# Regrouping the block-transposed query tiles (0 and 1 instead of 1 and 3) and their round trip through DRAM

A Trainium2 kernel in raw Bass, reviewed for correctness before it was run.

## The reference

~~~python
import numpy as np
import jax
import jax.numpy as jnp
def _softmax(x, axis=-1):
    return jax.nn.softmax(x, axis=axis)
def _gelu(x):
    return jax.nn.gelu(x, approximate=True)
def _silu(x):
    return jax.nn.silu(x)
def _sigmoid(x):
    return jax.nn.sigmoid(x)
def _layernorm(x, axis=-1, eps=1e-05):
    m = jnp.mean(x, axis=axis, keepdims=True)
    v = jnp.var(x, axis=axis, keepdims=True)
    return (x - m) / jnp.sqrt(v + eps)
def _scatter_add(tgt, idx, src, axis=0):
    return tgt.at[idx].add(src)
def _segment_sum(src, seg, n):
    return jax.ops.segment_sum(src, seg, n)
kernel_name = 'mk_xattn_ffn_d1_seqx_r4_0ca18f'
def setup_inputs(seed: int=0):
    np.random.seed(seed)
    _w = jnp.asarray
    def _rec_inputs():
        import jax
        import jax.numpy as jnp
        _rk = jax.random.key(seed)
        x = -0.0003929 + 0.9999 * jax.random.normal(jax.random.fold_in(_rk, 1), (16, 128, 1024), jnp.float32)
        _lenS = 128 - jax.random.randint(jax.random.fold_in(_rk, 7), (16,), 0, max(1, 128 // 4) + 1, jnp.int32)
        _lenS2 = 128 - jax.random.randint(jax.random.fold_in(_rk, 8), (16,), 0, max(1, 128 // 4) + 1, jnp.int32)
        _ctx_4096P = jax.random.normal(jax.random.fold_in(_rk, 11), (16, 16, 1024), jnp.float32)
        _ctx_4096c = jax.random.dirichlet(jax.random.fold_in(_rk, 511), 0.3 * jnp.ones((16,), jnp.float32), (16, 128))
        _ctx_4096t = jnp.einsum('bsk,bkd->bsd', _ctx_4096c, _ctx_4096P)
        _ctx_4096t = _ctx_4096t * jax.lax.rsqrt(jnp.mean(jnp.square(_ctx_4096t)) + 1e-12) * 0.953939
        ctx_4096 = 2.81802e-05 + 1.00001 * (_ctx_4096t + 0.3 * jax.random.normal(jax.random.fold_in(_rk, 611), (16, 128, 1024), jnp.float32))
        return (x, ctx_4096)
    x, ctx_4096 = _rec_inputs()
    def _L0_xattn_setup():
        import jax, jax.numpy as jnp
        import numpy as np
        DIM = 128
        HEADS = 8
        DIM_HEAD = 64
        HIDDEN = HEADS * DIM_HEAD
        SCALE = DIM_HEAD ** (-0.5)
        key = jax.random.key(seed)
        ks = jax.random.split(key, 9)
        b, n = (8, 1024)
        std = 1.0 / np.sqrt(DIM)
        return {'q': jax.random.normal(ks[0], (b, DIM, n), jnp.float32), 'k': jax.random.normal(ks[1], (b, DIM, n), jnp.float32), 'v': jax.random.normal(ks[2], (b, DIM, n), jnp.float32), 'Wq': jax.random.normal(ks[3], (HIDDEN, DIM), jnp.float32) * std, 'Wk': jax.random.normal(ks[4], (HIDDEN, DIM), jnp.float32) * std, 'Wv': jax.random.normal(ks[5], (HIDDEN, DIM), jnp.float32) * std, 'Wo': jax.random.normal(ks[6], (DIM, HIDDEN), jnp.float32) * (1.0 / np.sqrt(HIDDEN)), 'bo': jax.random.normal(ks[7], (DIM,), jnp.float32) * 0.01, 'g': jnp.ones((1, DIM, 1), jnp.float32)}
    _L0_xattn_all = _L0_xattn_setup()
    _L0_xattn_in = {k: v for k, v in _L0_xattn_all.items() if k in ('Wq', 'Wk', 'Wv', 'Wo', 'bo', 'g')}
    del _L0_xattn_all
    def _L0_ffn_setup():
        import jax, jax.numpy as jnp
        import numpy as np
        HID, BOT, RDIM, NSLOT, K, VB = (1024, 64, 48, 256, 8, 64)
        TAU_LOW, TAU_HIGH, EARLY_EXIT = (0.5, 2.0, 0.05)
        def _uncertainty(h, Wu1, bu1, Wu2, bu2):
            var = jnp.var(h, axis=-1)
            log_var = jnp.log1p(var)
            norm_var = log_var / (jnp.mean(log_var) + 1e-06)
            learned = (jax.nn.gelu(h @ Wu1.T + bu1) @ Wu2.T + bu2)[..., 0]
            return jnp.clip(norm_var * 0.5 + jax.nn.sigmoid(learned) * 2.5, 0.0, 5.0)
        key = jax.random.key(seed)
        ks = jax.random.split(key, 12)
        B, S = (2, 512)
        return {'hidden_states': jax.random.normal(ks[0], (B, S, HID), dtype=jnp.float32), 'Wq': jax.random.normal(ks[1], (BOT, HID), dtype=jnp.float32) / np.sqrt(HID), 'Wr': jax.random.normal(ks[2], (RDIM, BOT), dtype=jnp.float32) / np.sqrt(BOT), 'aux_keys': jax.random.normal(ks[3], (NSLOT, BOT), dtype=jnp.float32) * 0.01, 'aux_values': jax.random.normal(ks[4], (NSLOT, HID), dtype=jnp.float32) * 0.02, 'Wvd': jax.random.normal(ks[5], (VB, HID), dtype=jnp.float32) * 0.1 / np.sqrt(HID), 'Wvu': jax.random.normal(ks[6], (HID, VB), dtype=jnp.float32) * 0.1 / np.sqrt(VB), 'Wu1': jax.random.normal(ks[7], (HID // 4, HID), dtype=jnp.float32) / np.sqrt(HID), 'bu1': jnp.zeros((HID // 4,), dtype=jnp.float32), 'Wu2': jax.random.normal(ks[8], (1, HID // 4), dtype=jnp.float32) * 0.01, 'bu2': jnp.zeros((1,), dtype=jnp.float32), 'gate_w1': jnp.float32(0.5), 'gate_bias': jnp.float32(-1.0), 'log_rel': jnp.zeros((NSLOT,), dtype=jnp.float32)}
    _L0_ffn_all = _L0_ffn_setup()
    _L0_ffn_in = {k: v for k, v in _L0_ffn_all.items() if k in ('Wq', 'Wr', 'aux_keys', 'aux_values', 'Wvd', 'Wvu', 'Wu1', 'bu1', 'Wu2', 'bu2', 'gate_w1', 'gate_bias', 'log_rel')}
    del _L0_ffn_all
    return {'x': x, 'ctx_4096': ctx_4096, 'L0_xattn_Wq': _L0_xattn_in['Wq'], 'L0_xattn_Wk': _L0_xattn_in['Wk'], 'L0_xattn_Wv': _L0_xattn_in['Wv'], 'L0_xattn_Wo': _L0_xattn_in['Wo'], 'L0_xattn_bo': _L0_xattn_in['bo'], 'L0_xattn_g': _L0_xattn_in['g'], 'L0_ffn_Wq': _L0_ffn_in['Wq'], 'L0_ffn_Wr': _L0_ffn_in['Wr'], 'L0_ffn_aux_keys': _L0_ffn_in['aux_keys'], 'L0_ffn_aux_values': _L0_ffn_in['aux_values'], 'L0_ffn_Wvd': _L0_ffn_in['Wvd'], 'L0_ffn_Wvu': _L0_ffn_in['Wvu'], 'L0_ffn_Wu1': _L0_ffn_in['Wu1'], 'L0_ffn_bu1': _L0_ffn_in['bu1'], 'L0_ffn_Wu2': _L0_ffn_in['Wu2'], 'L0_ffn_bu2': _L0_ffn_in['bu2'], 'L0_ffn_gate_w1': _L0_ffn_in['gate_w1'], 'L0_ffn_gate_bias': _L0_ffn_in['gate_bias'], 'L0_ffn_log_rel': _L0_ffn_in['log_rel']}
def reference(x, ctx_4096, L0_xattn_Wq, L0_xattn_Wk, L0_xattn_Wv, L0_xattn_Wo, L0_xattn_bo, L0_xattn_g, L0_ffn_Wq, L0_ffn_Wr, L0_ffn_aux_keys, L0_ffn_aux_values, L0_ffn_Wvd, L0_ffn_Wvu, L0_ffn_Wu1, L0_ffn_bu1, L0_ffn_Wu2, L0_ffn_bu2, L0_ffn_gate_w1, L0_ffn_gate_bias, L0_ffn_log_rel):
    import jax
    import jax.numpy as jnp
    def _L0_xattn_ref(q, k, v, Wq, Wk, Wv, Wo, bo, g):
        import jax, jax.numpy as jnp
        import numpy as np
        DIM = 128
        HEADS = 8
        DIM_HEAD = 64
        HIDDEN = HEADS * DIM_HEAD
        SCALE = DIM_HEAD ** (-0.5)
        b = q.shape[0]
        qh = jnp.einsum('bcn,oc->bon', q, Wq).reshape(b, HEADS, DIM_HEAD, -1)
        kh = jnp.einsum('bcn,oc->bon', k, Wk).reshape(b, HEADS, DIM_HEAD, -1)
        vh = jnp.einsum('bcn,oc->bon', v, Wv).reshape(b, HEADS, DIM_HEAD, -1)
        qh = jax.nn.softmax(qh, axis=-2) * SCALE
        kh = jax.nn.softmax(kh, axis=-1)
        context = jnp.einsum('bhdn,bhen->bhde', kh, vh)
        out = jnp.einsum('bhde,bhdn->bhen', context, qh)
        out = out.reshape(b, HIDDEN, -1)
        out = jnp.einsum('bcn,oc->bon', out, Wo) + bo[None, :, None]
        norm = jnp.maximum(jnp.sqrt(jnp.sum(out * out, axis=1, keepdims=True)), 1e-12)
        return out / norm * g * np.sqrt(DIM)
    def _L0_ffn_ref(hidden_states, Wq, Wr, aux_keys, aux_values, Wvd, Wvu, Wu1, bu1, Wu2, bu2, gate_w1, gate_bias, log_rel):
        import jax, jax.numpy as jnp
        import numpy as np
        HID, BOT, RDIM, NSLOT, K, VB = (1024, 64, 48, 256, 8, 64)
        TAU_LOW, TAU_HIGH, EARLY_EXIT = (0.5, 2.0, 0.05)
        def _uncertainty(h, Wu1, bu1, Wu2, bu2):
            var = jnp.var(h, axis=-1)
            log_var = jnp.log1p(var)
            norm_var = log_var / (jnp.mean(log_var) + 1e-06)
            learned = (jax.nn.gelu(h @ Wu1.T + bu1) @ Wu2.T + bu2)[..., 0]
            return jnp.clip(norm_var * 0.5 + jax.nn.sigmoid(learned) * 2.5, 0.0, 5.0)
        query = hidden_states @ Wq.T
        rq = query @ Wr.T
        rk = aux_keys @ Wr.T
        router_scores = jnp.einsum('bsr,nr->bsn', rq, rk) / np.sqrt(RDIM) + log_rel
        top_scores, top_idx = jax.lax.top_k(router_scores, K)
        sel_keys = aux_keys[top_idx]
        attn = jnp.einsum('bsd,bskd->bsk', query, sel_keys) / np.sqrt(BOT) + log_rel[top_idx]
        w = jax.nn.softmax(attn, axis=-1)
        sel_vals = aux_values[top_idx]
        aux_out = jnp.einsum('bsk,bskh->bsh', w, sel_vals)
        aux_out = aux_out @ Wvd.T @ Wvu.T
        u = _uncertainty(hidden_states, Wu1, bu1, Wu2, bu2)
        u_norm = jnp.clip((u - TAU_LOW) / (TAU_HIGH - TAU_LOW), 0.0, 1.0)
        gate = jax.nn.sigmoid(gate_w1 * u_norm + gate_bias)
        gate = jnp.where(gate < EARLY_EXIT, 0.0, gate)
        return hidden_states + gate[..., None] * aux_out
    x = x + _L0_xattn_ref(_layernorm(x, axis=-1), ctx_4096, ctx_4096, L0_xattn_Wq, L0_xattn_Wk, L0_xattn_Wv, L0_xattn_Wo, L0_xattn_bo, L0_xattn_g)
    x = x + _L0_ffn_ref(_layernorm(x, axis=-1), L0_ffn_Wq, L0_ffn_Wr, L0_ffn_aux_keys, L0_ffn_aux_values, L0_ffn_Wvd, L0_ffn_Wvu, L0_ffn_Wu1, L0_ffn_bu1, L0_ffn_Wu2, L0_ffn_bu2, L0_ffn_gate_w1, L0_ffn_gate_bias, L0_ffn_log_rel)
    return x
_drawn_inputs = setup_inputs
def setup_inputs(seed=0):
    import zlib
    import numpy as np
    out = dict(_drawn_inputs(seed))
    spreads = {'L0_xattn_g': (1.0, 0.2), 'L0_ffn_bu1': (0.0, 2.0), 'L0_ffn_log_rel': (0.0, 2.0)}
    factors = {'L0_ffn_Wq': 64.0,
     'L0_ffn_Wr': 64.0,
     'L0_ffn_aux_keys': 63.089,
     'L0_ffn_aux_values': 62.484,
     'L0_ffn_Wvd': 62.958,
     'L0_ffn_Wvu': 62.297,
     'L0_ffn_Wu1': 64.0,
     'L0_ffn_Wu2': 64.0}
    for name, (base, spread) in spreads.items():
        noise = np.random.default_rng([zlib.crc32(name.encode()), seed]).standard_normal(out[name].shape)
        drawn = base * np.exp(spread * noise) if base else spread * noise
        out[name] = jnp.asarray(drawn.astype(out[name].dtype))
    for name, factor in factors.items():
        out[name] = (out[name] * factor).astype(out[name].dtype)
    return out
~~~

## The kernel before

This version passed the check below.

Parts that the change does not touch are left out, as marked.

~~~python
import concourse.bass as bass
from concourse import mybir
from contextlib import ExitStack
F32 = mybir.dt.float32
F32R = mybir.dt.float32r
ALU = mybir.AluOpType
ACT = mybir.ActivationFunctionType
AX = mybir.AxisListType.X
P = 128
B = 16
C = 128
N = 1024
H, DH = 8, 64
HD = H * DH
T = HD // P
J = N // P
HALF = N // 2
PAIR = 2 * H
EARLY = 8
YB = 4
BY_VECTOR = 4
BLK = 32
QUAD = P // BLK
MOVED = 16 * QUAD * QUAD
BY_BLOCKS = (1, 3)
BY_PE = tuple(i for i in range(4) if i not in BY_BLOCKS)
RESIDUAL_BY_VECTOR = B - 3
LN_EPS = 1e-5
NORM_FLOOR = 1e-24
BOT, RDIM, NSLOT, TOPK, VB = 64, 48, 256, 8, 64
UH = N // 4
UQ = UH + BOT
NEG = -3.0e38
TAU_LOW, TAU_HIGH, EARLY_EXIT = 0.5, 2.0, 0.05
def wait(engine, sem, value):
    if value > 0:
        engine.wait_ge(sem, value)
def place(h):
    return (h % 2) * (H // 2) + h // 2
def turned_by_pe(b, i):
    return len(BY_PE) * b + sum(t <= i for t in BY_PE)
def attention_ffn_kernel(nc, x, ctx_rows, ctx_cols, WqT_raw, WkT_raw, Wv_rows, WoT_rows, bo_row, g_col, Wuq_cols,
                         Wvd_cols, values_cols, WvuT_raw, keysT_raw, WrT_raw, Wr_raw, bu1_row, Wu2_row, bu2_row,
                         gate_w_row, gate_b_row, log_rel_row, identity, out):
    ctx = ExitStack()
    with ctx:
        def sb(name, shape, dt=F32, scope=ctx):
            return scope.enter_context(nc.sbuf_tensor(name, shape, dt))
        def sem(name):
            return ctx.enter_context(nc.semaphore(name))
        X = sb("x_all", [P, B, N])
# ... lines 52 to 58 left out
        VV = sb("VV", [P, NSLOT // P, P])
        scoreB = sb("scoreB", [P, 2 * NSLOT])
        q_hd = sb("q_hd", [P, 4, N])
        qs_sb = sb("qs_sb", [P, 2, N])
        qt = sb("qt", [P, len(BY_BLOCKS), N])
        junk = sb("junk", [P, 4, C])
        mt_sb = sb("mt_sb", [P, 2, T, C])
# ... lines 66 to 81 left out
        osum = sb("osum", [P, 2])
        nm2 = sb("nm2", [P, 2])
        ssq = sb("ssq", [P, 1])
        ve = sb("ve", [P, 1])
        ve2 = sb("ve2", [P, 1])
        l2c = sb("l2c", [P, J])
        rstd = sb("rstd", [P, 1])
        nb = sb("nb", [P, 1])
        mr = sb("mr", [P, 1])
        mr2 = sb("mr2", [P, 1])
        att = ExitStack()
        ctx_in = sb("ctx_in", [P, N], scope=att)
        ctx_hi = sb("ctx_hi", [P, 2, N], F32R, att)
        ctx_lo = sb("ctx_lo", [P, 2, N], F32R, att)
        WkT = [sb(f"WkT{s}", [P, HD], F32R, att) for s in ("_hi", "_lo")]
        ek = sb("ek", [P, 2, N], scope=att)
        kt = sb("kt", [P, T, N], scope=att)
        xn_hi = sb("xn_hi", [P, 2, N], F32R, att)
        xn_lo = sb("xn_lo", [P, 2, N], F32R, att)
        WqT = [sb(f"WqT{s}", [P, HD], F32R, att) for s in ("_hi", "_lo")]
        ekT = sb("ekT", [P, T, QUAD, J * BLK], scope=att)
        ctxT = sb("ctxT", [P, 2, J, C], scope=att)
        g_sb = sb("g_sb", [P, HD], scope=att)
        U = sb("U", [P, H, C], scope=att)
        att.close()
        q_turned = nc.dram_tensor("q_turned", (2, len(BY_BLOCKS), P, QUAD, 2 * T * BLK), F32, kind="Internal").ap()
        stage = q_hd[:, :, :].rearrange("p t n -> p (t n)")
        WqT_in, WkT_in = stage[:, 0:HD], stage[:, HD:2 * HD]
        Wv_in = stage[:, 2 * HD:3 * HD].rearrange("p (t c) -> p t c", t=T)
        WoT_in = stage[:, 3 * HD:4 * HD].rearrange("p (t c) -> p t c", t=T)
        stage2 = X[:, B - 4:, :].rearrange("p b n -> p (b n)")
        valuesT = stage2[:, 0:2 * N].rearrange("p (j s) -> p j s", j=J)
        WvdT = stage2[:, 2 * N:2 * N + HD].rearrange("p (j d) -> p j d", j=J)
        keysT = stage2[0:BOT, 2 * N + HD:2 * N + HD + NSLOT]
        WrT = stage2[0:BOT, 3 * N:3 * N + RDIM]
        Wr_in = stage2[0:RDIM, 3 * N + 64:3 * N + 64 + BOT]
        rkT = stage2[0:RDIM, 3 * N + 256:3 * N + 256 + NSLOT]
        ffn = ExitStack()
        Wuq_in = sb("Wuq_in", [P, J, UQ], scope=ffn)
        WuqT = [sb(f"WuqT{s}", [P, J, UQ], F32R, ffn) for s in ("_hi", "_lo")]
        q_rows = sb("q_rows", [P, B, P], scope=ffn)
        hbuf = sb("hbuf", [P, 2, N], scope=ffn)
        bu1 = sb("bu1", [P, UH], scope=ffn)
        hT = [sb(f"hT{s}", [P, 2, J, C], F32R, ffn) for s in ("_hi", "_lo")]
        Wu2 = sb("Wu2", [P, UH], scope=ffn)
        units = sb("units", [P, 2, UH], scope=ffn)
        query = sb("query", [P, B, C], scope=ffn)
        WvuT_in = sb("WvuT_in", [P, N], scope=ffn)
        WvuT_hi = sb("WvuT_hi", [P, N], F32R, ffn)
        WvuT_lo = sb("WvuT_lo", [P, N], F32R, ffn)
        bu2 = sb("bu2", [P, 1], scope=ffn)
# ... lines 133 to 156 left out
        ffn.close()
        y_out = q_hd
        def ps(name, shape):
            return ctx.enter_context(nc.psum_tensor(name, shape, F32))
        q_slot = ps("q_slot", [P, N])
        k_slot = ps("k_slot", [P, N])
        turn = ps("turn", [P, N])
        gm = ps("gm", [P, HALF])
        ob = ps("ob", [P, HALF])
# ... lines 166 to 168 left out
        def unit_psum(b):
            return gm if b < EARLY else turn[:, b % 2 * HALF:(b % 2 + 1) * HALF]
        def early_step(b, i):
            return 4 * (b - B - 1) + i
        small = [gm[:, :], ob[:, :]]
        w_psum = turn[:, 0:NSLOT]
        z_psum = turn[:, HALF:HALF + C]
        def score_psum(b):
            return k_slot[:, b * HALF:(b + 1) * HALF] if b < 2 else small[b % 2]
# ... lines 178 to 201 left out
        consts = sem("consts")
        k_weights = sem("k_weights")
        q_weights = sem("q_weights")
        gs_done = sem("gs_done")
        u_prod = sem("u_prod")
        u_done = sem("u_done")
        vv_prod = sem("vv_prod")
# ... lines 209 to 222 left out
        x_split = sem("x_split")
        ctx_hi_done = sem("ctx_hi_done")
        ctx_lo_done = sem("ctx_lo_done")
        k_prod = sem("k_prod")
        k_max = sem("k_max")
        k_exp = sem("k_exp")
        k_T = sem("k_T")
        k_moved = [sem(f"k_moved{k}") for k in range(2)]
        k_moved_first = [sem(f"k_moved_first{k}") for k in range(2)]
        krec_done = sem("krec_done")
        g_prod = sem("g_prod")
        g_copied = sem("g_copied")
        m_prod = sem("m_prod")
        mt_copied = sem("mt_copied")
        mt_biased = sem("mt_biased")
        q_prod = sem("q_prod")
        q_max = sem("q_max")
        q_sub = sem("q_sub")
        q_exp = sem("q_exp")
        q_sum = sem("q_sum")
        q_rec = sem("q_rec")
        q_mul = sem("q_mul")
        q_T = sem("q_T")
        q_copied = sem("q_copied")
        q_blocks = sem("q_blocks")
        q_written = [sem(f"q_written{i}") for i in BY_BLOCKS]
        q_back = [sem(f"q_back{i}") for i in BY_BLOCKS]
        o_back = sem("o_back")
        mean2_done = sem("mean2_done")
        nm2_done = sem("nm2_done")
        ssq_done = sem("ssq_done")
        o_prod = sem("o_prod")
        o_copied = sem("o_copied")
        bo_halved = sem("bo_halved")
        l2_sum = sem("l2_sum")
        l2_clamped = sem("l2_clamped")
        rn_pow = sem("rn_pow")
        o_scaled = sem("o_scaled")
        o_T = sem("o_T")
        x1_done = sem("x1_done")
        stats2 = sem("stats2")
        mv2_done = sem("mv2_done")
        ve2_done = sem("ve2_done")
        rstd2_done = sem("rstd2_done")
        mr2_done = sem("mr2_done")
        one_rstd2_done = sem("one_rstd2_done")
        nb2_done = sem("nb2_done")
        wuq_hi = sem("wuq_hi")
        wuq_lo = sem("wuq_lo")
        query_ones = sem("query_ones")
        half3_done = sem("half3_done")
        varh_step = sem("varh_step")
# ... lines 275 to 315 left out
        PERIODS = B + 3
        TABLES, FFN_DMAS = 3, 5
        def has(b):
            return 0 <= b < B
        def moved(b):
            return MOVED * b - MOVED // 2 if b else 0
        @block.sync
        def _(sp):
            def load_ctx(b):
                wait(sp, ctx_hi_done, b)
                wait(sp, ctx_lo_done, b)
                sp.dma_start(ctx_in[:, :], ctx_rows[b]).then_inc(ctx_loaded, 16)
            def load_ctxT(b):
                wait(sp, g_prod, 2 * (b - 1))
                sp.dma_start(ctxT[:, b % 2, :, :], ctx_cols[b]).then_inc(ctxT_in[b % 2], 16)
            def load_x(b):
                sp.dma_start(X[:, b, :], x[b]).then_inc(x_in[b % 2], 16)
            def move_k(b, half):
                sp.wait_ge(k_T, 4 * b + 2 * half + 2)
                wait(sp, g_prod, 2 * (b - 1) + half + 1)
                for q in range(QUAD):
                    for a in range(QUAD // 2 if b == 0 else QUAD):
                        sp.dma_start(ekT[q * BLK:(q + 1) * BLK, 2 * half:2 * half + 2, a, :],
                                     kt[a * BLK:(a + 1) * BLK, 2 * half:2 * half + 2,
                                        q * J * BLK:(q + 1) * J * BLK]).then_inc(k_moved[half], 16)
            def q_out(b, i):
                n = BY_BLOCKS.index(i)
                sp.wait_ge(q_blocks, len(BY_BLOCKS) * b + n + 1)
                wait(sp, q_back[n], 16 * QUAD * (b - 1))
                sp.dma_start(q_turned[b % 2, n].rearrange("p q x -> p (q x)"), qt[:, n, :]).then_inc(q_written[n], 16)
            def q_in(b, i):
                n = BY_BLOCKS.index(i)
                sp.wait_ge(q_written[n], 16 * (b + 1))
                wait(sp, o_prod, 4 * (b - 1) + i + 1)
                for q in range(QUAD):
                    sp.dma_start(q_hd[q * BLK:(q + 1) * BLK, i, :].rearrange("r (a x) -> r a x", a=QUAD),
                                 q_turned[b % 2, n, :, q, :].rearrange("(a r) x -> r a x", a=QUAD)).then_inc(q_back[n], 16)
            def ffn_tables():
                for half in range(2):
                    sp.wait_ge(k_moved[half], moved(B))
                sp.dma_start(bu1[:, :], bu1_row.broadcast_to([P, UH])).then_inc(ffn_in, 16)
                sp.wait_ge(q_prod, 4 * B)
                sp.wait_ge(g_prod, 2 * B)
                sp.wait_ge(m_prod, B)
                for src, dst in ((Wu2_row.broadcast_to([P, UH]), Wu2[:, :]),
                                 (bu2_row.broadcast_to([P, 1]), bu2[:, :]),
                                 (gate_w_row.broadcast_to([P, 1]), gate_w[:, :]),
                                 (gate_b_row.broadcast_to([P, 1]), gate_b[:, :])):
                    sp.dma_start(dst, src).then_inc(ffn_in, 16)
                sp.dma_start(WvuT_in[:, :], WvuT_raw).then_inc(wvu_in, 16)
            sp.dma_start(WkT_in, WkT_raw).then_inc(k_weights_in, 16)
            load_ctx(0)
            load_x(0)
            sp.dma_start(WqT_in, WqT_raw).then_inc(q_weights_in, 16)
            sp.dma_start(Wv_in, Wv_rows).then_inc(head_weights_in, 16)
            sp.dma_start(WoT_in, WoT_rows).then_inc(head_weights_in, 16)
            load_ctxT(0)
            load_ctx(1)
            load_x(1)
            sp.dma_start(ident[:, :], identity).then_inc(ident_in, 16)
            sp.dma_start(bo_bc[:, :], bo_row.broadcast_to([P, C])).then_inc(side_in, 16)
            sp.dma_start(g_in[:, :], g_col).then_inc(side_in, 16)
            load_ctxT(1)
            for b in range(B + 1):
                if 2 <= b + 1 < B:
                    load_x(b + 1)
                if has(b):
                    move_k(b, 0)
                for i in (0, 1):
                    if i in BY_BLOCKS and has(b - 1):
                        q_out(b - 1, i)
                if 2 <= b < B:
                    load_ctxT(b)
                if 2 <= b + 2 < B:
                    load_ctx(b + 2)
                for i in (0, 1):
                    if i in BY_BLOCKS and has(b - 1):
                        q_in(b - 1, i)
                if has(b):
                    move_k(b, 1)
                else:
                    ffn_tables()
                for i in (2, 3):
                    if i in BY_BLOCKS and has(b - 1):
                        q_out(b - 1, i)
                for i in (2, 3):
                    if i in BY_BLOCKS and has(b - 1):
                        q_in(b - 1, i)
            for b in range(B - BY_VECTOR):
                sp.wait_ge(y_ready, b + 1)
                sp.dma_start(out[b], y_out[:, b % YB, :]).then_inc(out_stored[b % YB], 16)
            parts = 0
            for b in range(B - BY_VECTOR, B):
                for cols in last_parts(b):
                    parts += 1
                    sp.wait_ge(y_last, parts)
                    sp.dma_start(out[b][:, cols], y_out[:, b % YB, cols]).then_inc(out_stored[b % YB], 16)
            for k in range(YB):
                sp.wait_ge(out_stored[k], 16 * (B // YB + (k == YB - 1)))
        @block.tensor
        def _(pe):
            def product(dst, lhs, rhs):
                nc.tensor.matmul(dst, lhs[0], rhs[0], start=True, stop=False)
                nc.tensor.matmul(dst, lhs[1], rhs[0], start=False, stop=False)
                return nc.tensor.matmul(dst, lhs[0], rhs[1], start=False, stop=True)
            def k_tile(b, i):
                pe.wait_ge(ctx_lo_done, b + 1)
                wait(pe, k_exp, 4 * b + i - (4 * b + i <= 4))
                for n in range(2):
                    cols = slice(n * HALF, (n + 1) * HALF)
                    last = product(k_psum(b, i)[:, cols], [w[:, i * P:(i + 1) * P] for w in WkT],
                                   [ctx_hi[:, b % 2, cols], ctx_lo[:, b % 2, cols]])
                last.then_inc(k_prod, 1)
            def q_pair(b, i):
# ... lines 430 to 436 left out
            def q_turn(b, i):
                pe.wait_ge(q_mul, 4 * b + i + 1)
                for t in range(T):
                    for n in range(2):
                        last = nc.tensor.transpose(turn[:, (2 * t + n) * P:(2 * t + n + 1) * P],
                                                   qs_sb[:, i % 2, n * HALF + t * P:n * HALF + (t + 1) * P],
                                                   ident[:, :])
                last.then_inc(q_T, 1)
            def g_part(b, half, js):
                if js[0] == 0:
                    pe.wait_ge(k_moved[half], moved(b + 1))
                    if b == 0:
                        pe.wait_ge(k_moved_first[half], MOVED // 2)
                    if half == 0:
                        pe.wait_ge(ctxT_in[b % 2], 16 * (b // 2 + 1))
                        wait(pe, mt_copied, b)
                cols = slice(half * 2 * P, (half + 1) * 2 * P)
                for j in js:
                    last = nc.tensor.matmul(gm[:, cols], ctxT[:, b % 2, j, :], ekT[:, 2 * half:2 * half + 2, :, j * BLK:(j + 1) * BLK],
                                            start=(j == 0), stop=(j == J - 1))
                if js[-1] == J - 1:
                    last.then_inc(g_prod, 1)
            def m_product(b):
                pe.wait_ge(g_copied, b + 1)
                for h in range(H):
                    r = DH * (h % 2)
                    last = nc.tensor.matmul(gm[r:r + DH, (h // 2) * C:(h // 2 + 1) * C],
                                            g_sb[:, h * DH:(h + 1) * DH], U[:, place(h), :], start=True, stop=True)
                last.then_inc(m_prod, 1)
            def o_pair(b, i):
                if i in BY_BLOCKS:
                    pe.wait_ge(q_back[BY_BLOCKS.index(i)], 16 * QUAD * (b + 1))
                else:
                    pe.wait_ge(q_copied, turned_by_pe(b, i))
                if i == 0:
                    pe.wait_ge(mt_biased, b + 1)
                    if b == 0:
                        pe.wait_ge(score_ready, 2)
                if i % 2 == 0:
                    wait(pe, o_copied, 2 * b + i // 2)
                by_pe = q_hd[:, i, :].rearrange("p (t n x) -> p t n x", t=T, n=2)
                by_blocks = q_hd[:, i, :].rearrange("p (n x t) -> p t n x", t=T, n=2)
                for n in range(2):
                    j = 2 * i + n
                    for t in range(T):
                        q = (by_blocks if i in BY_BLOCKS else by_pe)[:, t, n, :]
                        last = nc.tensor.matmul(ob[:, (j % 4) * C:(j % 4 + 1) * C], q, mt_sb[:, b % 2, t, :],
                                                start=(t == 0), stop=(t == T - 1))
                last.then_inc(o_prod, 1)
            def o_turn(b):
                pe.wait_ge(o_scaled, b + 1)
                for j in range(J):
                    tile = turn[:, (j // 2) * 2 * P:(j // 2 + 1) * 2 * P]
                    if j // 2 in BY_BLOCKS:
                        cols = tile.rearrange("p (n h a x) -> p h a n x", n=2, h=2, a=2)[:, j % 2, :, :, :]
                    else:
                        cols = tile[:, (j % 2) * P:(j % 2 + 1) * P]
                    last = nc.tensor.transpose(cols, o_sb[:, b % 2, j, :], ident[:, :])
                last.then_inc(o_T, 1)
            def head_products():
                pe.wait_ge(head_weights_in, 16 * 2)
                for h in range(H):
                    r = DH * (h % 2)
                    last = nc.tensor.matmul(turn[:, place(h) * C:(place(h) + 1) * C], Wv_in[r:r + DH, h // 2, :],
                                            WoT_in[r:r + DH, h // 2, :], start=True, stop=True)
                last.then_inc(u_prod, 1)
            def value_products(s):
                pe.wait_ge(values_in, 16 * 2)
                for j in range(J):
                    last = nc.tensor.matmul(ob[:, s * VB:(s + 1) * VB], valuesT[:, j, s * P:(s + 1) * P],
                                            WvdT[:, j, :], start=(j == 0), stop=(j == J - 1))
                last.then_inc(vv_prod, 1)
            def router_product():
                pe.wait_ge(table_in, 16 * TABLES)
                nc.tensor.matmul(ob[0:RDIM, NSLOT:2 * NSLOT], WrT, keysT, start=True, stop=True).then_inc(rk_prod, 1)
            def score_product():
                pe.wait_ge(vv_copied, 1)
                pe.wait_ge(rk_copied, 1)
                nc.tensor.matmul(ob[0:BOT, 0:NSLOT], Wr_in, rkT, start=True, stop=True).then_inc(b1_prod, 1)
            def h_transpose(b, k):
                pe.wait_ge(h_done, b + 1)
                wait(pe, hT_hi_done, b - 1)
# ... lines 519 to 581 left out
            def take_turn(user, b, i=0):
# ... lines 583 to 589 left out
                else:
                    used.append((x1_done, b + 1))
            pe.wait_ge(k_weights, 2)
            for b in range(PERIODS):
                p, o, e = b - 1, b - 2, b - 3
                for i in range(4):
# ... lines 596 to 599 left out
                    if b == 1 and i == 1:
                        value_products(1)
                        router_product()
                    qb, qi = (p, i - 2) if i >= 2 else (o, i + 2)
                    if has(qb) and qi in BY_PE:
                        if qb == 0 and qi == BY_PE[0]:
                            pe.wait_ge(u_done, 1)
                            pe.wait_ge(ident_in, 16)
                        take_turn(q_turn, qb, qi)
                        q_turn(qb, qi)
                    if has(p):
                        if p == 0 and i == 0:
                            pe.wait_ge(q_weights, 2)
                            pe.wait_ge(k_exp, 4)
                        q_pair(p, i)
# ... lines 615 to 652 left out
            def f_product(b, k):
# ... lines 654 to 660 left out
                for n in range(2):
                    cols = slice(n * HALF, (n + 1) * HALF)
                    nc.tensor.matmul(slot[k][:, cols], zT[:, k, :], WvuT_hi[:, cols], start=True, stop=False)
                    last = nc.tensor.matmul(slot[k][:, cols], zT[:, k, :], WvuT_lo[:, cols], start=False, stop=True)
                last.then_inc(f_prod, 1)
            pe.wait_ge(units_biased, B)
# ... lines 667 to 680 left out
        def _(act):
# ... lines 682 to 705 left out
            def q_exponential(b, i):
                act.wait_ge(q_sub, 4 * b + i + 1)
                nc.scalar.activation(qs_sb[:, i % 2, :], qs_sb[:, i % 2, :], ACT.Exp).then_inc(q_exp, 1)
            def q_copy(b, i):
                act.wait_ge(q_T, turned_by_pe(b, i))
                wait(act, o_prod, 4 * (b - 1) + i + 1)
                nc.scalar.copy(q_hd[:, i, :], turn[:, :]).then_inc(q_copied, 1)
            def o_copy(b, half):
                act.wait_ge(o_prod, 4 * b + 2 * (half + 1))
                wait(act, x1_done, b - 1)
                if half == 0:
# ... lines 717 to 728 left out
            def o_scale(b):
                act.wait_ge(o_T, b + 1)
                act.wait_ge(gs_done, 1)
                wait(act, nm2_done, b - 1)
                nc.scalar.activation(o_sb[:, b % 2, :, :].rearrange("p j c -> p (j c)"), turn[:, :], ACT.Copy,
                                     scale=gs[:, :], accum_out=osum[:, b % 2:b % 2 + 1]).then_inc(o_back, 1)
            def square_sum(b):
# ... lines 736 to 740 left out
            def mt_scale(b):
                act.wait_ge(m_prod, b + 1)
                act.wait_ge(krec_done, b + 1)
                wait(act, o_prod, 4 * (b - 1))
                for t in range(T):
                    last = nc.scalar.mul(mt_sb[:, b % 2, t, :], gm[:, t * C:(t + 1) * C], krec[:, t:t + 1])
# ... lines 747 to 763 left out
            def hidden_step(b):
# ... lines 765 to 773 left out
                if 0 < b < B:
                    unit_sum(b - 1, (b - 1) % 2)
            for weights, raw, come, done in ((WkT, WkT_in, k_weights_in, k_weights),
                                             (WqT, WqT_in, q_weights_in, q_weights)):
                act.wait_ge(come, 16)
                nc.scalar.copy(weights[0][:, :], raw).then_inc(done, 1)
# ... lines 780 to 786 left out
            k_exponential(0, 2)
            k_exponential(0, 3)
            for b in range(PERIODS):
                p, o, e = b - 1, b - 2, b - 3
                for i in range(4):
                    if i == 0 and has(o):
                        mt_scale(o)
                    if i == 0 and has(e):
                        o_copy(e, 1)
                    if i == 2 and has(o):
                        o_copy(o, 0)
                    if b == B + 1 and i == 0:
                        act.wait_ge(q_prod, 4 * B)
                        act.wait_ge(m_prod, B)
                        hT_high(0, 0)
                        h_scale(1, 1)
                    qb, qi = (p, i - 1) if i else (o, 3)
                    if has(qb):
                        q_exponential(qb, qi)
                    if 0 < b < B:
                        k_exponential(b, i)
                    if i == 1 and 0 < b and has(b + 1):
                        ctx_high(b + 1)
                    qb, qi = (p, i - 2) if i >= 2 else (o, i + 2)
                    if has(qb) and qi in BY_PE:
                        if qb == 0 and qi == BY_PE[0]:
                            act.wait_ge(k_weights, 2)
                            act.wait_ge(q_weights, 2)
                        q_copy(qb, qi)
                    if i == 0 and has(e):
                        o_square(e, 1)
                    if i == 3 and has(o):
                        o_square(o, 0)
                    if i == 3 and 0 <= e < RESIDUAL_BY_VECTOR:
                        o_scale(e)
                    if i == 1 and 0 < b < B:
                        x_layernorm(b)
                    if i == 1 and 0 <= e - 1 < RESIDUAL_BY_VECTOR:
                        square_sum(e - 1)
                    if i == 2:
                        if has(p):
                            g_copy(p)
                        if 0 < b < B:
                            x_high(b)
                    if b == 1 and i == 0:
                        act.wait_ge(u_prod, 1)
                        nc.scalar.mul(U[:, :, :].rearrange("p h c -> p (h c)"), turn[:, :],
                                      float(DH) ** -0.5).then_inc(u_done, 1)
                    if b == 1 and i == 1:
                        act.wait_ge(vv_prod, NSLOT // P)
                        act.wait_ge(rk_prod, 1)
                        nc.scalar.copy(VV[:, :, :].rearrange("p s (r d) -> p s r d", d=VB),
                                       ob[:, 0:2 * VB].rearrange("p (s d) -> p s d", d=VB).unsqueeze(2).broadcast_to(
# ... lines 840 to 902 left out
        def _(pool):
# ... lines 904 to 922 left out
            def q_scale(b, i):
                pool.wait_ge(q_rec, 4 * b + i + 1)
                e = qs_sb[:, i % 2, :].rearrange("p (m d) -> p m d", d=DH)
                nc.gpsimd.tensor_tensor(e, e, qrec[:, i % 2, :].unsqueeze(2).broadcast_to([P, PAIR, DH]),
                                        ALU.mult).then_inc(q_mul, 1)
# ... lines 928 to 974 left out
            def move_k(half):
                pool.wait_ge(k_T, 2 * half + 2)
                for q in range(QUAD):
                    for a in range(QUAD // 2, QUAD):
                        nc.gpsimd.dma_start(ekT[q * BLK:(q + 1) * BLK, 2 * half:2 * half + 2, a, :],
                                            kt[a * BLK:(a + 1) * BLK, 2 * half:2 * half + 2,
                                               q * J * BLK:(q + 1) * J * BLK]).then_inc(k_moved_first[half], 16)
            rstd_pow(0)
            nc.gpsimd.dma_start(valuesT, values_cols).then_inc(values_in, 16)
# ... lines 984 to 993 left out
            for b in range(PERIODS):
                p, o, e = b - 1, b - 2, b - 3
                for i in range(4):
# ... lines 997 to 1002 left out
                    if early_step(b, i) == 0:
                        hidden_sum(0)
                    qb, qi = (p, i - 1) if i else (o, 3)
                    if has(qb):
                        q_scale(qb, qi)
                    if i == 0 and 0 < b < B:
                        rstd_pow(b)
# ... lines 1010 to 1045 left out
        def _(dve):
            V = nc.vector
# ... lines 1048 to 1072 left out
            def q_shift(b, i):
                n = 4 * b + i
                q = q_slot[:, :].rearrange("p (m d) -> p m d", d=DH)
                dve.wait_ge(q_prod, n + 1)
                wait(dve, q_sub, n)
                V.tensor_reduce(qm[:, :], q, AX, ALU.max).then_inc(q_max, 1)
                dve.wait_ge(q_max, n + 1)
                if n >= 2 and (n - 2) % 4 in BY_PE:
                    dve.wait_ge(q_T, turned_by_pe((n - 2) // 4, (n - 2) % 4))
                if n >= 2 and (n - 2) % 4 in BY_BLOCKS:
                    dve.wait_ge(q_blocks, len(BY_BLOCKS) * ((n - 2) // 4) + BY_BLOCKS.index((n - 2) % 4) + 1)
                V.tensor_tensor(qs_sb[:, i % 2, :].rearrange("p (m d) -> p m d", d=DH), q,
                                qm[:, :].unsqueeze(2).broadcast_to([P, PAIR, DH]), ALU.subtract).then_inc(q_sub, 1)
            def q_reciprocal(b, i):
                n = 4 * b + i
                dve.wait_ge(q_exp, n + 1)
                wait(dve, q_rec, n)
                V.tensor_reduce(qsum[:, :], qs_sb[:, i % 2, :].rearrange("p (m d) -> p m d", d=DH), AX,
                                ALU.add).then_inc(q_sum, 1)
                dve.wait_ge(q_sum, n + 1)
                wait(dve, q_mul, n - 1)
                V.reciprocal(qrec[:, i % 2, :], qsum[:, :]).then_inc(q_rec, 1)
            def q_block_turn(b, i):
                n = BY_BLOCKS.index(i)
                dve.wait_ge(q_mul, 4 * b + i + 1)
                wait(dve, q_written[n], 16 * b)
                V.transpose(qt[:, n, :].rearrange("p (m x t) -> p m t x", m=QUAD * 2, t=T),
                            qs_sb[:, i % 2, :].rearrange("p (m q x) -> p q m x", q=QUAD, m=2 * T)).then_inc(q_blocks, 1)
            def residual(b):
                dve.wait_ge(o_T, b + 1)
                dve.wait_ge(x1_done, b)
                V.scalar_tensor_tensor(X[:, b, :], turn[:, :], gs[:, :], X[:, b, :], ALU.mult,
                                       ALU.add).then_inc(x1_done, 1)
            def statistics(b):
                dve.wait_ge(x1_done, b + 1)
                wait(dve, mv2_done, b)
                for s in range(2):
                    V.bn_stats(st2[:, 6 * s:6 * s + 6], X[:, b, s * HALF:(s + 1) * HALF]).then_inc(stats2, 1)
                dve.wait_ge(stats2, 2 * (b - RESIDUAL_BY_VECTOR + 1))
                V.bn_aggr(mv2[:, b, :], st2[:, :]).then_inc(mv2_done, 1)
            def hT_low(b, k):
                dve.wait_ge(hT_hi_done, b + 1)
                wait(dve, units_prod, b - 1)
                V.tensor_tensor(hT[1][:, k, :, :], slot[k][:, :].rearrange("p (j c) -> p j c", j=J),
                                hT[0][:, k, :, :].bitcast(F32), ALU.subtract).then_inc(hT_lo_done, 1)
            def unit_bias(b, k):
                dve.wait_ge(units_prod, b + 1)
                wait(dve, learned_done, b - 1)
                V.tensor_tensor(units[:, k, :], unit_psum(b)[:, 0:UH], bu1[:, :], ALU.add).then_inc(units_biased, 1)
            def query_rows(b):
                V.tensor_copy(q_rows[:, b, 0:BOT], unit_psum(b)[:, UH:UQ]).then_inc(rows_copied, 1)
            def query_copy(b, k):
                dve.wait_ge(rows_T, b + 1)
# ... lines 1126 to 1183 left out
            def finish(b, k):
# ... lines 1185 to 1187 left out
                wait(dve, out_stored[b % YB], 16 * (b // YB))
                for cols in last_parts(b):
                    V.scalar_tensor_tensor(y_out[:, b % YB, cols], slot[k][:, cols], oscale[:, b, :], X[:, b, cols],
                                           ALU.mult, ALU.add).then_inc(y_last, 1)
            def hidden_step(b):
# ... lines 1193 to 1223 left out
            def weights_low(weights, raw, done):
                dve.wait_ge(done, 1)
                V.tensor_tensor(weights[1][:, :], raw, weights[0][:, :].bitcast(F32), ALU.subtract).then_inc(done, 1)
            weights_low(WkT, WkT_in, k_weights)
            dve.wait_ge(ctx_hi_done, 1)
            V.tensor_tensor(ctx_lo[:, 0, :], ctx_in[:, :], ctx_hi[:, 0, :].bitcast(F32),
                            ALU.subtract).then_inc(ctx_lo_done, 1)
            x_statistics(0)
            weights_low(WqT, WqT_in, q_weights)
            x_bias()
            k_maximum(0, 0)
# ... lines 1235 to 1237 left out
            for b in range(PERIODS):
                p, o, e = b - 1, b - 2, b - 3
                for i in range(4):
# ... lines 1241 to 1245 left out
                    if 0 < b < B:
                        k_maximum(b, i)
                    qb, qi = (p, i - 1) if i else (o, 3)
                    if has(qb):
                        q_reciprocal(qb, qi)
                    if i == 0 and 0 < b < B:
                        x_statistics(b)
                    if i == 1:
                        if has(p):
                            k_scale(p)
                    qb, qi = (p, i - 2) if i >= 2 else (o, i + 2)
                    if has(qb) and qi in BY_BLOCKS:
                        q_block_turn(qb, qi)
                    if has(p):
                        q_shift(p, i)
# ... lines 1261 to 1317 left out
INPUTS = ["x", "ctx_4096", "L0_xattn_Wq", "L0_xattn_Wk", "L0_xattn_Wv", "L0_xattn_Wo", "L0_xattn_bo", "L0_xattn_g",
# ... lines 1319 to 1321 left out
def layouts(a):
# ... lines 1323 to 1328 left out
    return {
        "x": a["x"],
        "ctx_rows": ctx,
        "ctx_cols": ctx.reshape(B, C, QUAD, J, BLK).transpose(0, 2, 4, 3, 1).reshape(B, P, J, C),
        "WqT_raw": a["L0_xattn_Wq"].T,
        "WkT_raw": a["L0_xattn_Wk"].T,
# ... lines 1335 to 1353 left out
def kernel(**inputs):
# ... lines 1355 to 1359 left out
    aps = {n: nc.dram_tensor(n, a.shape, mybir.dt.from_np(a.dtype), kind="ExternalInput").ap()
           for n, a in arrays.items()}
    out = nc.dram_tensor("out", (B, C, N), F32, kind="ExternalOutput").ap()
# ... lines 1363 to 1366 left out
~~~

## The change

Of the four query tiles per batch, the first two are now turned by VectorE's 32×32 transposes and the last two by TensorE. Both block-turned tiles share one interleaved buffer, so a batch needs one store to DRAM and four loads with 2 KiB runs. The new layout makes the stationary operand of the output product contiguous. The output transpose scatters its columns accordingly, and the guard on the staged weights moves to the queue that now overwrites them.

~~~diff
--- before.py
+++ after.py
@@ -21,9 +21,9 @@
 BY_VECTOR = 4
 BLK = 32
 QUAD = P // BLK
 MOVED = 16 * QUAD * QUAD
-BY_BLOCKS = (1, 3)
+BY_BLOCKS = (0, 1)
 BY_PE = tuple(i for i in range(4) if i not in BY_BLOCKS)
 RESIDUAL_BY_VECTOR = B - 3
 LN_EPS = 1e-5
 NORM_FLOOR = 1e-24
@@ -103,9 +103,9 @@
         ctxT = sb("ctxT", [P, 2, J, C], scope=att)
         g_sb = sb("g_sb", [P, HD], scope=att)
         U = sb("U", [P, H, C], scope=att)
         att.close()
-        q_turned = nc.dram_tensor("q_turned", (2, len(BY_BLOCKS), P, QUAD, 2 * T * BLK), F32, kind="Internal").ap()
+        q_turned = nc.dram_tensor("q_turned", (2, P, QUAD, T * P), F32, kind="Internal").ap()
         stage = q_hd[:, :, :].rearrange("p t n -> p (t n)")
         WqT_in, WkT_in = stage[:, 0:HD], stage[:, HD:2 * HD]
         Wv_in = stage[:, 2 * HD:3 * HD].rearrange("p (t c) -> p t c", t=T)
         WoT_in = stage[:, 3 * HD:4 * HD].rearrange("p (t c) -> p t c", t=T)
@@ -244,10 +244,10 @@
         q_mul = sem("q_mul")
         q_T = sem("q_T")
         q_copied = sem("q_copied")
         q_blocks = sem("q_blocks")
-        q_written = [sem(f"q_written{i}") for i in BY_BLOCKS]
-        q_back = [sem(f"q_back{i}") for i in BY_BLOCKS]
+        q_written = sem("q_written")
+        q_back = sem("q_back")
         o_back = sem("o_back")
         mean2_done = sem("mean2_done")
         nm2_done = sem("nm2_done")
         ssq_done = sem("ssq_done")
@@ -337,20 +337,23 @@
                     for a in range(QUAD // 2 if b == 0 else QUAD):
                         sp.dma_start(ekT[q * BLK:(q + 1) * BLK, 2 * half:2 * half + 2, a, :],
                                      kt[a * BLK:(a + 1) * BLK, 2 * half:2 * half + 2,
                                         q * J * BLK:(q + 1) * J * BLK]).then_inc(k_moved[half], 16)
-            def q_out(b, i):
-                n = BY_BLOCKS.index(i)
-                sp.wait_ge(q_blocks, len(BY_BLOCKS) * b + n + 1)
-                wait(sp, q_back[n], 16 * QUAD * (b - 1))
-                sp.dma_start(q_turned[b % 2, n].rearrange("p q x -> p (q x)"), qt[:, n, :]).then_inc(q_written[n], 16)
-            def q_in(b, i):
-                n = BY_BLOCKS.index(i)
-                sp.wait_ge(q_written[n], 16 * (b + 1))
-                wait(sp, o_prod, 4 * (b - 1) + i + 1)
+            def q_out(b):
+                sp.wait_ge(q_blocks, 2 * b + 2)
+                wait(sp, q_back, 16 * QUAD * (b - 1))
+                sp.dma_start(q_turned[b % 2].rearrange("p q x -> p (q x)"),
+                             qt[:, :, :].rearrange("p i x -> p (i x)")).then_inc(q_written, 16)
+            def q_in(b):
+                if b == 0:
+                    sp.wait_ge(k_weights, 2)
+                    sp.wait_ge(q_weights, 2)
+                    sp.wait_ge(u_prod, 1)
+                sp.wait_ge(q_written, 16 * (b + 1))
+                wait(sp, o_prod, 4 * (b - 1) + 2)
                 for q in range(QUAD):
-                    sp.dma_start(q_hd[q * BLK:(q + 1) * BLK, i, :].rearrange("r (a x) -> r a x", a=QUAD),
-                                 q_turned[b % 2, n, :, q, :].rearrange("(a r) x -> r a x", a=QUAD)).then_inc(q_back[n], 16)
+                    sp.dma_start(q_hd[q * BLK:(q + 1) * BLK, 0:2, :].rearrange("r i (a x) -> r (i a) x", a=2),
+                                 q_turned[b % 2, :, q, :].rearrange("(a r) x -> r a x", a=QUAD)).then_inc(q_back, 16)
             def ffn_tables():
                 for half in range(2):
                     sp.wait_ge(k_moved[half], moved(B))
                 sp.dma_start(bu1[:, :], bu1_row.broadcast_to([P, UH])).then_inc(ffn_in, 16)
@@ -380,28 +383,20 @@
                 if 2 <= b + 1 < B:
                     load_x(b + 1)
                 if has(b):
                     move_k(b, 0)
-                for i in (0, 1):
-                    if i in BY_BLOCKS and has(b - 1):
-                        q_out(b - 1, i)
+                if has(b - 1):
+                    q_out(b - 1)
                 if 2 <= b < B:
                     load_ctxT(b)
                 if 2 <= b + 2 < B:
                     load_ctx(b + 2)
-                for i in (0, 1):
-                    if i in BY_BLOCKS and has(b - 1):
-                        q_in(b - 1, i)
+                if has(b - 1):
+                    q_in(b - 1)
                 if has(b):
                     move_k(b, 1)
                 else:
                     ffn_tables()
-                for i in (2, 3):
-                    if i in BY_BLOCKS and has(b - 1):
-                        q_out(b - 1, i)
-                for i in (2, 3):
-                    if i in BY_BLOCKS and has(b - 1):
-                        q_in(b - 1, i)
             for b in range(B - BY_VECTOR):
                 sp.wait_ge(y_ready, b + 1)
                 sp.dma_start(out[b], y_out[:, b % YB, :]).then_inc(out_stored[b % YB], 16)
             parts = 0
@@ -464,9 +459,9 @@
                                             g_sb[:, h * DH:(h + 1) * DH], U[:, place(h), :], start=True, stop=True)
                 last.then_inc(m_prod, 1)
             def o_pair(b, i):
                 if i in BY_BLOCKS:
-                    pe.wait_ge(q_back[BY_BLOCKS.index(i)], 16 * QUAD * (b + 1))
+                    pe.wait_ge(q_back, 16 * QUAD * (b + 1))
                 else:
                     pe.wait_ge(q_copied, turned_by_pe(b, i))
                 if i == 0:
                     pe.wait_ge(mt_biased, b + 1)
@@ -474,9 +469,9 @@
                         pe.wait_ge(score_ready, 2)
                 if i % 2 == 0:
                     wait(pe, o_copied, 2 * b + i // 2)
                 by_pe = q_hd[:, i, :].rearrange("p (t n x) -> p t n x", t=T, n=2)
-                by_blocks = q_hd[:, i, :].rearrange("p (n x t) -> p t n x", t=T, n=2)
+                by_blocks = q_hd[:, i, :].rearrange("p (n t x) -> p t n x", t=T, n=2)
                 for n in range(2):
                     j = 2 * i + n
                     for t in range(T):
                         q = (by_blocks if i in BY_BLOCKS else by_pe)[:, t, n, :]
@@ -485,13 +480,12 @@
                 last.then_inc(o_prod, 1)
             def o_turn(b):
                 pe.wait_ge(o_scaled, b + 1)
                 for j in range(J):
-                    tile = turn[:, (j // 2) * 2 * P:(j // 2 + 1) * 2 * P]
                     if j // 2 in BY_BLOCKS:
-                        cols = tile.rearrange("p (n h a x) -> p h a n x", n=2, h=2, a=2)[:, j % 2, :, :, :]
+                        cols = turn[:, 0:QUAD * P].rearrange("p (m a x) -> p a m x", m=QUAD, a=QUAD)[:, j, :, :]
                     else:
-                        cols = tile[:, (j % 2) * P:(j % 2 + 1) * P]
+                        cols = turn[:, j * P:(j + 1) * P]
                     last = nc.tensor.transpose(cols, o_sb[:, b % 2, j, :], ident[:, :])
                 last.then_inc(o_T, 1)
             def head_products():
                 pe.wait_ge(head_weights_in, 16 * 2)
@@ -808,11 +802,8 @@
                     if i == 1 and 0 < b and has(b + 1):
                         ctx_high(b + 1)
                     qb, qi = (p, i - 2) if i >= 2 else (o, i + 2)
                     if has(qb) and qi in BY_PE:
-                        if qb == 0 and qi == BY_PE[0]:
-                            act.wait_ge(k_weights, 2)
-                            act.wait_ge(q_weights, 2)
                         q_copy(qb, qi)
                     if i == 0 and has(e):
                         o_square(e, 1)
                     if i == 3 and has(o):
@@ -1094,11 +1085,14 @@
                 V.reciprocal(qrec[:, i % 2, :], qsum[:, :]).then_inc(q_rec, 1)
             def q_block_turn(b, i):
                 n = BY_BLOCKS.index(i)
                 dve.wait_ge(q_mul, 4 * b + i + 1)
-                wait(dve, q_written[n], 16 * b)
-                V.transpose(qt[:, n, :].rearrange("p (m x t) -> p m t x", m=QUAD * 2, t=T),
-                            qs_sb[:, i % 2, :].rearrange("p (m q x) -> p q m x", q=QUAD, m=2 * T)).then_inc(q_blocks, 1)
+                wait(dve, q_written, 16 * b)
+                turned = qt[:, :, :].rearrange("p i x -> p (i x)").rearrange("p (q t i n x) -> p i n t q x", q=QUAD, t=T,
+                                                                             i=2, n=2)
+                V.transpose(turned[:, n, :, :, :, :],
+                            qs_sb[:, i % 2, :].rearrange("p (n t q x) -> p n t q x", n=2, t=T,
+                                                         q=QUAD)).then_inc(q_blocks, 1)
             def residual(b):
                 dve.wait_ge(o_T, b + 1)
                 dve.wait_ge(x1_done, b)
                 V.scalar_tensor_tensor(X[:, b, :], turn[:, :], gs[:, :], X[:, b, :], ALU.mult,
~~~

## The check

The check is the build for the chip, then a run in the instruction-level simulator with its race detector on. The run must end, and the outputs must be finite and agree with the reference within bounds. The ways it can end:

A. it passes
B. a data race: two accesses to the same memory (SBUF, PSUM or DRAM) that nothing orders, a PSUM bank conflict among them
C. a semaphore race: a wait that different increments can meet, or an increment or clear that is not ordered with a wait and can change what the wait sees
D. deadlock or hang: instructions wait on each other for ever, whether the build finds the cycle, the simulator stops, or the run times out
E. NaN or inf turns up in an output or on the way
F. wrong values: finite, but they differ from the reference by more than the check allows
G. a read of memory that was never written or still holds another tile's data, or an access out of bounds
H. the build refuses the kernel: no space, an operand or instruction that the hardware rules do not allow, or a check of the builder such as low-precision accumulation
I. the chip stops the program with an error

## The review, before the run

**Layout.**
- The source is `(n t q x)` and the destination is `(q t i n x)`, 4·4·2·2·32 = 2048 columns. The two tiles together fill `qt`.
- A 32×32 transpose leaves partition `32a + r`, where `a` is the position block and `r` the feature within its block.
- `q_in` sends `(a r), q, x` to partition `32q + r`, free `a*512 + (t i n x)`. The merge `(i a)` is legal because 1024 = 2·512.
- `o_pair` reads `(n t x)` of tile i, so j = 2i+n is `a` and the rows are `(i n x)`.
- `o_turn` writes row (m, x) of tile j to column 128m + 32j + x, which is the true position. Tiles 0..3 stay in `turn[:, 0:512]`, one bank. Tiles 4..7 keep the plain layout.

**`qt`.** Both writes wait for `q_written` at 16b, so the previous store has finished reading. `q_out` waits for `q_blocks` at 2b+2, so both tiles are present.

**`q_turned`.** It has two slots. `q_out(b)` waits for `q_back` at 64(b-1), which is the read of batch b-2. `q_in` waits for the store at 16(b+1).

**Mixed increments on `q_back`.** `q_in(b)` waits for `o_prod` at 4(b-1)+2. That count implies `o_pair(b-1,1)`, which waited for 64b. Loads of two batches are never in flight together.

**`q_hd`.**
- The staged weights occupy columns 0..2047, which are tiles 0 and 1. Only `q_in(0)` overwrites them, after `k_weights` 2, `q_weights` 2 and `u_prod` 1, which cover every reader shown.
- `q_copy` now writes only tiles 2 and 3, so dropping its waits is sound. Its own `o_prod` wait remains.

**`qs_sb`.** `q_shift` at i=0,1 waits for `q_T` of (o,2) and (o,3). At i=2,3 it waits for `q_blocks` 2p+1 and 2p+2, and the block turn precedes it in the code. `turned_by_pe` gives 2b+1 and 2b+2.

**`turn`.**
- The order per period is now `q_turn(o,2)`, `q_turn(o,3)`, then `o_turn(e)`. The old schedule could only work with `o_turn(e)` after the i=2 turn and before the next period's first turn. Both query turns now come earlier than that.
- `q_turn(o,3)` needs `q_copied(o,2)` from ScalarE at i=0, and `q_mul(o,3)` from the Pool at i=0. Neither appears to need TensorE's i=1 work.

**Later `u_done` wait.** TensorE now waits for it at period 2, perhaps after `m_product(0)` has read `U`. `m_product` waits for `g_copied`. ScalarE increments that after writing `U`, in order, as the `last` idiom already assumes.

**Sync queue.**
- The waits for tile 3 at the end of an iteration are gone. `move_k`, `load_ctxT` and `load_ctx` carry their own waits.
- `load_x(b+1)` shares a semaphore with `load_x(b-1)`. `k_T` at 4(b-1)+4, waited for in `move_k(b-1,1)`, should follow VectorE's `x_statistics(b-1)`.
- `q_out(b-1)` still waits on VectorE's period b, i=3, as before, so the queue gains no later dependency.

**Least trusted place.** This is the `V.transpose` destination. Its order n, t, q, x has steps 32, 128, 512, 1, so nothing merges and four free dimensions remain. The old call needed three on each side. The Trainium skill's "SBUF — State Buffer" gives an operand a 4-D element layout with the partition count held separately, so four should fit. A narrower layout for this instruction would make the build refuse it.

**Second doubt.** At period 17, TensorE and ScalarE now handle tile (15,3) at i=1, between FFN start-up steps. `q_mul(15,3)` follows `hidden_sum(0)` on the Pool. A cycle would need that sum to depend on i=1 work, and its body is not shown. As a start-up step it should depend only on earlier results.

**Numerics.** Unchanged; only data movement differs.

Chances: A 64%, B 5%, C 3%, D 9%, E 1%, F 4%, G 1%, H 12%, I 1%.

Forecast: A

## The result

The version passed the check. It also gave the right result on a Trainium2 chip.

## Why

The run shows that the build accepted the kernel, the race detector stayed quiet and the values agreed. The printed lines account for most of that.

**Index chain.** `q_block_turn` puts column (n, t, q, r) of tile i, partition 32a + x, at partition 32a + r of `qt`, in column order `(q t i n x)`. `q_in` reads `"(a r) x -> r a x"` and lands it at partition 32q + r, column 512a + 128t + 64i + 32n + x of the two tiles taken as 2048 columns.
- `o_pair` reads `"p (n t x) -> p t n x"`, so its j = 2i + n is this a, and its 128 rows are m = 2i + n of the source tile with x inside.
- The true position is 128m + 32a + x. `o_turn` writes exactly there with `"p (m a x) -> p a m x"` and index `j`.
- Keeping the old `(n x t)` view in `o_pair`, or the plain columns in `o_turn`, would have given finite wrong values. Neither was run.

**Transpose operand.** The destination in `V.transpose` has four free dimensions with steps 32, 128, 512 and 1. The pass shows that the build takes this form.

**Merged semaphores.** Each batch adds 16 to `q_written` and 4·16 = 64 to `q_back`.
- `q_in(b)` waits for `q_written` at 16(b+1) before SP reaches the next store, so two stores are never in flight.
- `wait(sp, o_prod, 4 * (b - 1) + 2)` comes after `o_pair(b-1, 1)`, which itself waited for `q_back` at 64b. Loads of two batches therefore never mix their increments.
- The same wait protects tiles 0 and 1 of `q_hd`. It is not their sole cover: at i = 2 ScalarE's `o_copy(b-1, 0)` waits for the same `o_prod` count ahead of `q_exponential(b, 1)`, on which `q_blocks` at 2b+2, and so the store, depends.

**DRAM slots and `qt`.** `q_out(b)` waits for `q_back` at 64(b-1), the loads of batch b-2, which used the same slot `b % 2`. Both writes to `qt` wait for `q_written` at 16b.

**`qs_sb`.** In a period, VectorE's code has `q_block_turn(p, 0)` before `q_shift(p, 2)`, and `q_block_turn(p, 1)` before `q_shift(p, 3)`. The shifts wait for `q_blocks` 2p+1 and 2p+2. Shifts 0 and 1 wait for `q_T` 2o+1 and 2o+2, where o = p-1.

**`turn` and progress.** TensorE turns (o,2) at i = 0 and (o,3) at i = 1. ScalarE's `q_copy` of each sits at the same i, and its `o_scale(e)` is later, at i = 3. Pool's `q_scale(o, 3)` is at i = 0, ahead of TensorE's need at i = 1. No waiter among these stands before its holder in a way that closes a circle.

**Staged weights.** `stage` columns 0..2047 are tiles 0 and 1 of `q_hd`. `q_in(0)` overwrites them after waiting for `k_weights` 2, `q_weights` 2 and `u_prod` 1. `q_copy` now touches only tiles 2 and 3, so its old guard is not needed there. VectorE's queue order may already have covered some of these waits, so the result does not show that each is necessary.

**Not settled.** Most of the body of `take_turn`, the place of `m_product(0)` relative to the later `u_done` wait, and `hidden_sum(0)` are left out. For these the pass shows only that the orders hold; the printed lines do not show how.

## On a chip

The chip run gave the right result, but one run does not cover every timing of the trip through DRAM. There the order rests on waiting for the full completion count, which the Trainium skill's "DMA: Bandwidth & Descriptors" names as what shows that the data has landed. The code does this with `q_written` at 16(b+1) and `q_back` at 64(b+1).

## The review in hindsight

The forecast was right. The deciding step was the layout trace, from "partition `32a + r`" through to "column 128m + 32j + x, which is the true position". It closed the wrong-value case, and the counts for the merged `q_back` closed the semaphore case.

The place named as least trusted, the `V.transpose` destination with four free dimensions, was a fair doubt. The general 4-D operand layout was the right support, and the build accepted it.

The claim on `turn` that the old schedule "could only work with `o_turn(e)` after the i=2 turn" was stated without its proof. The printed lines give it for the batches that `o_scale` handles. In the old version ScalarE's `q_copy(p, 0)` at i=2 stood before `o_scale(e)` at i=3. An `o_turn(e)` placed ahead of the i=2 turn would have left that copy waiting for a turn which in turn waited for the later `o_scale`. For the last three batches, which VectorE's `residual` handles, the placement is in lines left out.

## What to carry to other kernels

When a data layout is changed on the way through several engines, follow one element by its indices from the first write to the final column, since each rearrange can look right alone. When several semaphores are merged into one, find the wait that keeps the next batch's increments from starting before the previous count was consumed. When a buffer gets a different first writer, list every reader of its old contents and check that the new writer's queue is ordered after each of them.
